# A change to a kernel

A Trainium2 kernel in Tile. Each change is traced through the code before it is run; then its result is given, and at the end why.

## The inputs

The reference program's inputs, by name, type and shape:

~~~text
L0_attn_x: float32 [4, 512, 128]
L0_attn_w_qkv: float32 [384, 128]
L0_attn_b_qkv: float32 [384]
L0_attn_w_out: float32 [128, 128]
L0_attn_b_out: float32 [128]
L0_ffn_Wg: float32 [128, 8]
L0_ffn_W1: float32 [8, 128, 256]
L0_ffn_b1: float32 [8, 256]
L0_ffn_W2: float32 [8, 256, 128]
L0_ffn_b2: float32 [8, 128]
L0_c: float32 [4, 128]
L0_wmod: float32 [128, 768]
L1_attn_Wq: float32 [128, 128]
L1_attn_Wk: float32 [128, 128]
L1_attn_Wv: float32 [128, 128]
L1_attn_Wo: float32 [128, 128]
L1_attn_bo: float32 [128]
L1_attn_betas: float32 [1, 4, 1, 1]
L1_attn_mem: float32 [4, 32, 32]
L1_attn_z: float32 [4, 32, 1]
L1_ffn_Wqkv: float32 [6, 128, 3072]
L1_ffn_q_scale: float32 [6, 64]
L1_ffn_k_scale: float32 [6, 64]
L1_ffn_Wo: float32 [6, 1024, 128]
L1_ffn_ln_g: float32 [6, 128]
L1_ffn_ln_b: float32 [6, 128]
L1_ffn_W1: float32 [6, 128, 682]
L1_ffn_b1: float32 [6, 682]
L1_ffn_W2: float32 [6, 341, 128]
L1_ffn_b2: float32 [6, 128]
L1_c: float32 [4, 128]
L1_wmod: float32 [128, 768]
~~~

## The kernel

This version passes the check below.

~~~python
from contextlib import ExitStack
import numpy as np
import concourse.bass as bass
import concourse.tile as tile
from concourse import mybir
from concourse._compat import with_exitstack
F32 = mybir.dt.float32
BF16 = mybir.dt.bfloat16
AF = mybir.ActivationFunctionType
ALU = mybir.AluOpType
AX = mybir.AxisListType
PSUM = bass.MemoryType.PSUM
B, S, D = 4, 512, 128
P = 128
NT = B * S
TB = S // P
H0, HD0 = 16, 8
KA = HD0 + 2
E, FH = 8, 256
H1, HD1 = 4, 32
DEPTH, HW, HDW, WIN = 6, 16, 64, 32
INNER = HW * HDW
NHP = HW // 2
DI = int(D * 4 * 2 / 3)
FCH = [(c * P, min(P, DI - c * P)) for c in range((DI + P - 1) // P)]
HALF = HDW // 2
GQ = 2 * WIN
GK = 3 * WIN
EPS = 1e-5
NEG = -1e30
@with_exitstack
def adaln_kernel(ctx: ExitStack, tc: tile.TileContext, a: dict):
    nc = tc.nc
    mm = nc.tensor.matmul
    tr = nc.tensor.transpose
    act = nc.scalar.activation
    vec, pool_e = nc.vector, nc.gpsimd
    const = ctx.enter_context(tc.tile_pool(name="const", bufs=1))
    state = ctx.enter_context(tc.tile_pool(name="state", bufs=1))
    ln = ctx.enter_context(tc.tile_pool(name="ln", bufs=2))
    def load(src, shape, name, pool=const, q=None, **kw):
        t = pool.tile(list(shape), F32, name=name, **kw)
        (q or nc.sync).dma_start(t, src)
        return t
    xT = [load(a["xT"][:, b * S : (b + 1) * S], [P, S], f"xT{b}", state) for b in range(B)]
    zT = [state.tile([P, S], F32, name=f"zT{b}") for b in range(B)]
    ident = load(a["ident"], [P, P], "ident")
    ident_b = const.tile([P, P], BF16, name="ident_b")
    vec.tensor_copy(ident_b, ident)
    cmask_b = const.tile([P, P], BF16, name="cmask_b")
    wmask_b = const.tile([P, 2, 4, GK], BF16, name="wmask_b")
    with tc.tile_pool(name="masks", bufs=1) as mp:
        vec.tensor_copy(cmask_b, load(a["cmask"], [P, P], "cmask_f", mp))
        pool_e.tensor_copy(wmask_b, load(a["wmask"], [P, 2, 4, GK], "wmask_f", mp))
    mean_w = const.tile([P, P], F32, name="mean_w")
    pool_e.memset(mean_w, 1.0 / D)
    ones_w = const.tile([P, P], F32, name="ones_w")
    pool_e.memset(ones_w, 1.0)
    mhalf = const.tile([P, 2 * HW], F32, name="mhalf")
    pool_e.memset(mhalf, -0.5)
    wl = ctx.enter_context(tc.tile_pool(name="wl", bufs=2))
    early = ctx.enter_context(ExitStack())
    w0 = early.enter_context(tc.tile_pool(name="w0", bufs=1))
    wa = early.enter_context(tc.tile_pool(name="wa", bufs=1))
    conds = [
        (load(a[f"c{n}T"], [P, B], f"cT{n}", wa), load(a[f"wmod{n}"], [P, 6 * D], f"wmod{n}", wa))
        for n in range(2)
    ]
    wqk = load(a["wqk0"], [P, 2, 4, P], "wqk0", w0)
    bqk = load(a["bqk0"], [P, 2, 4], "bqk0", w0)
    pos = load(a["pos0"], [P, 2, S], "pos0", w0, nc.scalar)
    wv = load(a["wv0"], [P, D], "wv0", w0)
    bv = w0.tile([P, D], F32, name="bv0")
    nc.sync.dma_start(bv, a["bv0"].broadcast_to([P, D]))
    wo0 = load(a["wo0"], [P, D], "wo0", w0)
    bo0 = load(a["bo0"], [P, 1], "bo0", w0)
    wg = load(a["wg"], [P, E], "wg", wa)
    ew1 = load(a["ew1"], [P, E, FH], "ew1", wa)
    ew2 = load(a["ew2"], [P, E, 2, D], "ew2", wa, nc.scalar)
    eb1 = load(a["eb1"], [P, E, 2], "eb1", wa)
    eb2 = load(a["eb2"], [E, D], "eb2", wa)
    sel = load(a["sel"], [E, E, P], "sel", wa)
    low = wa.tile([P, E, E], F32, name="low")
    nc.sync.dma_start(low, a["low"].broadcast_to([P, E, E]))
    wqkv1 = load(a["wqkv1"], [P, 3, D], "wqkv1", wa)
    wo1 = load(a["wo1"], [P, D], "wo1", wa)
    bo1 = load(a["bo1"], [P, 1], "bo1", wa)
    gb = wa.tile([P, H1], F32, name="gb1")
    nc.sync.dma_start(gb, a["betas"].broadcast_to([P, H1]))
    mz = wa.tile([P, D + H1], F32, name="mz")
    pool_e.memset(mz, 0.0)
    for h in range(H1):
        r = slice(h * HD1, (h + 1) * HD1)
        nc.sync.dma_start(mz[r, h * HD1 : (h + 1) * HD1], a["mem"][h])
        nc.sync.dma_start(mz[r, D + h : D + h + 1], a["z"][h])
    def load_layer(l):
        wqkv = load(a["Wqkv"][l], [P, 3 * INNER], "wqkv2", wl)
        wo = load(a["Wo"][l].rearrange("(h p) d -> p h d", p=P), [P, NHP, D], "wo2", wl)
        w1 = load(a["W1"][l], [P, 2 * DI], "w12", wl)
        w2 = wl.tile([P, len(FCH), D], F32, name="w22")
        for c, (r0, m) in enumerate(FCH):
            nc.sync.dma_start(w2[0:m, c, :], a["W2"][l, r0 : r0 + m, :])
        prm = load(a["prm"][l], [P, 9], "prm", wl)
        scl = wl.tile([P, 2, 2, HDW], F32, name="scl")
        for w, nm in enumerate(("q_scale", "k_scale")):
            row = a[nm][l : l + 1, :]
            nc.scalar.dma_start(scl[:, w, 0, :], row.broadcast_to([P, HDW]))
            nc.scalar.dma_start(scl[:, w, 1, 0:HALF], row[:, HALF:].broadcast_to([P, HALF]))
            nc.scalar.dma_start(scl[:, w, 1, HALF:], row[:, 0:HALF].broadcast_to([P, HALF]))
        return wqkv, wo, w1, w2, prm, scl
    layers = {0: load_layer(0)}
    rope = load(a["rope"], [P, 4, TB, HDW], "rope", const)
    def layernorm(src, ps, scale, bias, out):
        pm = ps.tile([P, S], F32, name="ln_ps", tag="small")
        mm(pm, mean_w, src, start=True, stop=True)
        xc = ln.tile([P, S], F32, name="ln_xc")
        vec.tensor_tensor(xc, src, pm, ALU.subtract)
        sq = ln.tile([P, S], F32, name="ln_sq")
        act(sq, xc, AF.Square)
        pv = ps.tile([P, S], F32, name="ln_ps", tag="small")
        for t in range(TB):
            mm(pv[:, t : t + 1], sq[:, t * P : (t + 1) * P], mean_w[:, 0:1], start=True, stop=True)
        rs = ln.tile([P, TB], F32, name="ln_rs")
        vec.tensor_scalar(rs, pv[:, 0:TB], EPS, None, ALU.add)
        rp = ln.tile([P, TB], F32, name="ln_rp")
        pool_e.tensor_tensor(rp, rs, mhalf[:, 0:TB], ALU.pow)
        dg = ln.tile([P, TB, P], F32, name="ln_dg")
        vec.tensor_tensor(
            dg,
            ident.unsqueeze(1).broadcast_to([P, TB, P]),
            rp.unsqueeze(2).broadcast_to([P, TB, P]),
            ALU.mult,
        )
        pb = ps.tile([P, S], F32, name="ln_ps", tag="small")
        mm(pb, ones_w, dg.rearrange("p t q -> p (t q)"), start=True, stop=True)
        xn = ln.tile([P, S], F32, name="ln_xn")
        vec.tensor_tensor(xn, xc, pb, ALU.mult)
        pool_e.tensor_scalar(out, xn, scale, bias, ALU.mult, ALU.add)
    def modulation(layer, ps):
        cT, wm = conds[layer]
        e = const.tile([P, B], F32, name=f"mod_e{layer}")
        act(e, cT, AF.Exp, scale=-1.0)
        vec.tensor_scalar(e, e, 1.0, None, ALU.add)
        vec.reciprocal(e, e)
        sl = const.tile([P, B], F32, name=f"mod_s{layer}")
        vec.tensor_tensor(sl, cT, e, ALU.mult)
        pm = ps.tile([P, S], F32, name="mod_ps", tag="small")
        for i in range(6):
            mm(pm[:, i * B : (i + 1) * B], wm[:, i * D : (i + 1) * D], sl, start=True, stop=True)
        mod = const.tile([P, 6, B], F32, name=f"mod{layer}")
        vec.tensor_copy(mod.rearrange("p s b -> p (s b)"), pm[:, 0 : 6 * B])
        for i in (1, 4):
            vec.tensor_scalar(mod[:, i, :], mod[:, i, :], 1.0, None, ALU.add)
        for i in (2, 5):
            g = mod[:, i, :]
            sg = const.tile([P, B], F32, name=f"mod_sg{layer}{i}")
            vec.tensor_scalar(sg, g, 0.0, 2.0, ALU.is_ge, ALU.mult)
            vec.tensor_scalar(sg, sg, -1.0, None, ALU.add)
            ab = const.tile([P, B], F32, name=f"mod_ab{layer}{i}")
            vec.scalar_tensor_tensor(ab, g, -1.0, g, ALU.mult, ALU.max)
            vec.tensor_scalar(ab, ab, 0.25, None, ALU.max)
            vec.tensor_tensor(g, sg, ab, ALU.mult)
        return mod
    def col(mod, i, b):
        return mod[:, i, b : b + 1]
    def pipeline(units, stages):
        last = max(lag for _, lag in stages)
        for i in range(len(units) + last):
            for f, lag in stages:
                if 0 <= i - lag < len(units):
                    f(units[i - lag])
    class Causal:
        def __init__(self, pools, qb, q, k, v, o, rs):
            self.ps_s, self.ps_t, self.work = pools
            self.qb, self.kl = qb, (qb + 1) * P
            self.q, self.k, self.v, self.o, self.rs = q, k, v, o, rs
        def scores(self):
            qb, kl = self.qb, self.kl
            s = self.ps_s.tile([P, S], F32, name="ca_s")
            mm(s[:, :kl], self.q, self.k[:, :kl], start=True, stop=False)
            mm(s[:, qb * P : kl], ident_b, cmask_b, start=False, stop=True)
            nm = self.work.tile([P, 1], F32, name="ca_nm", bufs=4)
            vec.reduce_max(nm, s[:, :kl], axis=AX.X, negate=True)
            self.p = self.work.tile([P, S], F32, name="ca_p", bufs=4)
            act(self.p[:, :kl], s[:, :kl], AF.Exp, bias=nm, accum_out=self.rs)
        def turn(self):
            kl = self.kl
            t = self.ps_t.tile([P, S], F32, name="ca_t")
            for kb in range(self.qb + 1):
                tr(t[:, kb * P : (kb + 1) * P], self.p[:, kb * P : (kb + 1) * P], ident)
            self.pt = self.work.tile([P, S], F32, name="ca_pt", bufs=3)
            vec.tensor_copy(self.pt[:, :kl], t[:, :kl])
        def values(self):
            for kb in range(self.qb + 1):
                mm(
                    self.o,
                    self.pt[:, kb * P : (kb + 1) * P],
                    self.v[:, kb, :],
                    start=(kb == 0),
                    stop=(kb == self.qb),
                )
    with ExitStack() as ph:
        io = ph.enter_context(tc.tile_pool(name="io0", bufs=2))
        work = ph.enter_context(tc.tile_pool(name="work0", bufs=2))
        ps = ph.enter_context(tc.tile_pool(name="ps0", bufs=1, space=PSUM))
        ps_s = ph.enter_context(tc.tile_pool(name="ps0s", bufs=3, space=PSUM))
        ps_t = ph.enter_context(tc.tile_pool(name="ps0t", bufs=2, space=PSUM))
        ps_o = ph.enter_context(tc.tile_pool(name="ps0o", bufs=2, space=PSUM))
        mod0 = modulation(0, ps)
        qks = (float(1.0 / np.sqrt(np.float32(HD0))), 1.0)
        bqs = w0.tile([P, 4], F32, name="bqs0")
        vec.tensor_scalar(bqs, bqk[:, 0, :], qks[0], None, ALU.mult)
        add = w0.tile([P, 2, 4, S], F32, name="add0")
        for w in range(2):
            for j in range(4):
                bc = bqs[:, j : j + 1] if w == 0 else bqk[:, 1, j : j + 1]
                pool_e.tensor_scalar(add[:, w, j, :], pos[:, w, :], bc, 1.0, ALU.add, ALU.mult)
        def project(b):
            hT = io.tile([P, S], F32, name="hT0")
            layernorm(xT[b], ps, col(mod0, 1, b), col(mod0, 0, b), hT)
            qk = io.tile([P, 2, 4, S], F32, name="qk0")
            for w in range(2):
                for j in range(4):
                    pp = ps.tile([P, S], F32, name="pp0", tag="small")
                    mm(pp, wqk[:, w, j, :], hT, start=True, stop=True)
                    vec.scalar_tensor_tensor(
                        qk[:, w, j, :], pp, qks[w], add[:, w, j, :], ALU.mult, ALU.add
                    )
            pv = ps.tile([P, S], F32, name="pv0", tag="small")
            for t in range(TB):
                mm(pv[:, t * P : (t + 1) * P], hT[:, t * P : (t + 1) * P], wv, start=True, stop=True)
            v = io.tile([P, TB, D], F32, name="v0")
            vec.tensor_tensor(
                v,
                pv.rearrange("p (t d) -> p t d", t=TB),
                bv.unsqueeze(1).broadcast_to([P, TB, D]),
                ALU.add,
            )
            return qk, v, io.tile([P, S], F32, name="oT0")
        def merge(b, qb, o, rs, oT):
            rr = work.tile([P, H0], F32, name="rr0", bufs=3)
            vec.reciprocal(rr, rs)
            on = work.tile([P, H0, HD0], F32, name="on0")
            vec.tensor_tensor(
                on,
                o.rearrange("p (h d) -> p h d", h=H0),
                rr.unsqueeze(2).broadcast_to([P, H0, HD0]),
                ALU.mult,
            )
            to = ps_t.tile([P, S], F32, name="ca_t")
            tr(to[:, 0:P], on.rearrange("p h d -> p (h d)"), ident)
            nc.scalar.copy(oT[:, qb * P : (qb + 1) * P], to[:, 0:P])
            if qb == TB - 1:
                py = ps.tile([P, S], F32, name="py0", tag="small")
                mm(py, wo0, oT, start=True, stop=True)
                y = io.tile([P, S], F32, name="y0", bufs=1)
                vec.tensor_scalar(y, py, bo0, col(mod0, 2, b), ALU.add, ALU.mult)
                pool_e.tensor_tensor(xT[b], xT[b], y, ALU.add)
        proj, outs = {0: project(0)}, {}
        def head0(unit):
            b, qb, h = unit
            if h == 0:
                outs[b, qb] = (
                    ps_o.tile([P, D], F32, name="o0"),
                    work.tile([P, H0], F32, name="rs0", bufs=3),
                )
                if qb == TB - 1 and b + 1 < B:
                    proj[b + 1] = project(b + 1)
            qk, v, _ = proj[b]
            o, rs = outs[b, qb]
            i, j = divmod(h, 4)
            g = slice(32 * i, 32 * i + KA)
            hd = slice(h * HD0, (h + 1) * HD0)
            heads[unit] = Causal(
                (ps_s, ps_t, work),
                qb,
                qk[g, 0, j, qb * P : (qb + 1) * P],
                qk[g, 1, j, :],
                v[:, :, hd],
                o[:, hd],
                rs[:, h : h + 1],
            )
            heads[unit].scores()
        def tail0(unit):
            b, qb, h = unit
            heads.pop(unit).values()
            if h == H0 - 1:
                merge(b, qb, *outs.pop((b, qb)), proj[b][2])
        heads = {}
        pipeline(
            [(b, qb, h) for b in range(B) for qb in range(TB) for h in range(H0)],
            [(head0, 0), (lambda unit: heads[unit].turn(), 2), (tail0, 3)],
        )
    with ExitStack() as ph:
        io = ph.enter_context(tc.tile_pool(name="io0f", bufs=2))
        work = ph.enter_context(tc.tile_pool(name="work0f", bufs=3))
        ps = ph.enter_context(tc.tile_pool(name="ps0f", bufs=2, space=PSUM))
        ps_h = ph.enter_context(tc.tile_pool(name="ps0h", bufs=2, space=PSUM))
        ps_b = ph.enter_context(tc.tile_pool(name="ps0b", bufs=2, space=PSUM))
        ps_o = ph.enter_context(tc.tile_pool(name="ps0fo", bufs=2, space=PSUM))
        for b in range(B):
            hT = io.tile([P, S], F32, name="hT0f")
            layernorm(xT[b], ps, col(mod0, 4, b), col(mod0, 3, b), hT)
            pl = ps.tile([P, S], F32, name="pl", tag="small")
            for t in range(TB):
                mm(pl[:, t * E : (t + 1) * E], hT[:, t * P : (t + 1) * P], wg, start=True, stop=True)
            pl3 = pl[:, 0 : TB * E].rearrange("p (t e) -> p t e", t=TB)
            nm = work.tile([P, TB], F32, name="r_nm")
            vec.reduce_max(nm, pl3, axis=AX.X, negate=True)
            ex = work.tile([P, TB, E], F32, name="r_ex")
            vec.tensor_tensor(ex, pl3, nm.unsqueeze(2).broadcast_to([P, TB, E]), ALU.add)
            act(ex, ex, AF.Exp)
            rank = work.tile([P, TB * E], F32, name="r_rank")
            cmp = work.tile([P, TB, E, E], F32, name="r_cmp")
            eq = work.tile([P, TB, E, E], F32, name="r_eq")
            for t in range(TB):
                other = ex[:, t, :].unsqueeze(1).broadcast_to([P, E, E])
                own = ex[:, t, :].unsqueeze(2).broadcast_to([P, E, E])
                vec.tensor_tensor(cmp[:, t], other, own, ALU.is_gt)
                vec.tensor_tensor(eq[:, t], other, own, ALU.is_equal)
                vec.tensor_tensor(eq[:, t], eq[:, t], low, ALU.mult)
            cf = cmp.rearrange("p t e f -> p (t e f)")
            vec.tensor_tensor(cf, cf, eq.rearrange("p t e f -> p (t e f)"), ALU.add)
            vec.reduce_sum(rank, cmp.rearrange("p t e f -> p (t e) f"), axis=AX.X)
            exf = ex.rearrange("p t e -> p (t e)")
            vec.scalar_tensor_tensor(exf, rank, 1.5, exf, ALU.is_lt, ALU.mult)
            sm = work.tile([P, TB], F32, name="r_sm")
            vec.reduce_sum(sm, ex, axis=AX.X)
            vec.reciprocal(sm, sm)
            vec.tensor_tensor(ex, ex, sm.unsqueeze(2).broadcast_to([P, TB, E]), ALU.mult)
            pt = ps.tile([P, S], F32, name="r_pt", tag="small")
            for t in range(TB):
                tr(pt[0:E, t * P : (t + 1) * P], ex[:, t, :], ident)
            sT = io.tile([E, S], F32, name="sT")
            nc.scalar.copy(sT, pt[0:E, :])
            po = ps_o.tile([P, S], F32, name="po")
            mm(po, eb2, sT, start=True, stop=False)
            for e in range(E):
                pb = ps_b.tile([P, S], F32, name="pb")
                mm(pb, sel[:, e, :], sT, start=True, stop=True)
                for c in range(2):
                    p1 = ps_h.tile([P, S], F32, name="p1")
                    mm(p1, ew1[:, e, c * P : (c + 1) * P], hT, start=True, stop=True)
                    h1 = work.tile([P, S], F32, name="h1")
                    act(h1, p1, AF.Relu, bias=eb1[:, e, c : c + 1])
                    hs = work.tile([P, S], F32, name="hs")
                    vec.tensor_tensor(hs, h1, pb, ALU.mult)
                    mm(po, ew2[:, e, c, :], hs, start=False, stop=(e == E - 1 and c == 1))
            vec.scalar_tensor_tensor(xT[b], po, col(mod0, 5, b), xT[b], ALU.mult, ALU.add)
    with ExitStack() as ph:
        io = ph.enter_context(tc.tile_pool(name="io1", bufs=2))
        work = ph.enter_context(tc.tile_pool(name="work1", bufs=2))
        ps = ph.enter_context(tc.tile_pool(name="ps1", bufs=1, space=PSUM))
        ps_s = ph.enter_context(tc.tile_pool(name="ps1s", bufs=2, space=PSUM))
        ps_t = ph.enter_context(tc.tile_pool(name="ps1t", bufs=2, space=PSUM))
        ps_o = ph.enter_context(tc.tile_pool(name="ps1o", bufs=2, space=PSUM))
        mod1 = modulation(1, ps)
        g1 = wa.tile([P, H1], F32, name="g1")
        act(g1, gb, AF.Exp, scale=-1.0)
        vec.tensor_scalar(g1, g1, 1.0, None, ALU.add)
        vec.reciprocal(g1, g1)
        g1c = wa.tile([P, H1], F32, name="g1c")
        vec.tensor_scalar(g1c, g1, -1.0, 1.0, ALU.mult, ALU.add)
        def project(b):
            hT = io.tile([P, S], F32, name="hT1")
            layernorm(xT[b], ps, col(mod1, 1, b), col(mod1, 0, b), hT)
            qk = io.tile([P, 2, S], F32, name="qk1")
            for w in range(2):
                pp = ps.tile([P, S], F32, name="pp1", tag="small")
                mm(pp, wqkv1[:, w, :], hT, start=True, stop=True)
                nc.scalar.copy(qk[:, w, :], pp)
            pv = ps.tile([P, S], F32, name="pv1", tag="small")
            for t in range(TB):
                ts = slice(t * P, (t + 1) * P)
                mm(pv[:, ts], hT[:, ts], wqkv1[:, 2, :], start=True, stop=True)
            v = io.tile([P, TB, D], F32, name="v1")
            vec.tensor_copy(v.rearrange("p t d -> p (t d)"), pv)
            sq = io.tile([P, S], F32, name="sq1")
            vec.tensor_scalar(sq, qk[:, 0, :], 0.0, None, ALU.min)
            act(sq, sq, AF.Exp)
            vec.scalar_tensor_tensor(sq, qk[:, 0, :], 0.0, sq, ALU.max, ALU.add)
            return qk, v, io.tile([P, S], F32, name="oT1"), sq
        def merge(b, qb, o, rs, oT, sq):
            pm = ps_o.tile([P, D + H1], F32, name="pm1", bufs=1)
            mm(pm, sq[:, qb * P : (qb + 1) * P], mz, start=True, stop=True)
            ra = work.tile([P, H1], F32, name="ra1")
            vec.reciprocal(ra, rs)
            vec.tensor_tensor(ra, ra, g1c, ALU.mult)
            rm = work.tile([P, H1], F32, name="rm1")
            vec.tensor_scalar(rm, pm[:, D : D + H1], 1e-6, None, ALU.add)
            vec.reciprocal(rm, rm)
            vec.tensor_tensor(rm, rm, g1, ALU.mult)
            oa = work.tile([P, H1, HD1], F32, name="oa1")
            vec.tensor_tensor(
                oa,
                o.rearrange("p (h d) -> p h d", h=H1),
                ra.unsqueeze(2).broadcast_to([P, H1, HD1]),
                ALU.mult,
            )
            om = work.tile([P, H1, HD1], F32, name="om1")
            vec.tensor_tensor(
                om,
                pm[:, 0:D].rearrange("p (h d) -> p h d", h=H1),
                rm.unsqueeze(2).broadcast_to([P, H1, HD1]),
                ALU.mult,
            )
            vec.tensor_tensor(oa, oa, om, ALU.add)
            to = ps_t.tile([P, S], F32, name="ca_t")
            tr(to[:, 0:P], oa.rearrange("p h d -> p (h d)"), ident)
            nc.scalar.copy(oT[:, qb * P : (qb + 1) * P], to[:, 0:P])
            if qb == TB - 1:
                py = ps.tile([P, S], F32, name="py1", tag="small")
                mm(py, wo1, oT, start=True, stop=True)
                y = io.tile([P, S], F32, name="y1")
                vec.tensor_scalar(y, py, bo1, col(mod1, 2, b), ALU.add, ALU.mult)
                pool_e.tensor_tensor(xT[b], xT[b], y, ALU.add)
                layernorm(xT[b], ps, col(mod1, 4, b), col(mod1, 3, b), zT[b])
        proj, outs = {0: project(0)}, {}
        def head1(unit):
            b, qb, h = unit
            if h == 0:
                outs[b, qb] = (
                    ps_o.tile([P, D], F32, name="o1"),
                    work.tile([P, H1], F32, name="rs1", bufs=3),
                )
                if qb == TB - 1 and b + 1 < B:
                    proj[b + 1] = project(b + 1)
            qk, v = proj[b][:2]
            o, rs = outs[b, qb]
            r = slice(h * HD1, (h + 1) * HD1)
            heads[unit] = Causal(
                (ps_s, ps_t, work),
                qb,
                qk[r, 0, qb * P : (qb + 1) * P],
                qk[r, 1, :],
                v[:, :, r],
                o[:, r],
                rs[:, h : h + 1],
            )
            heads[unit].scores()
        def tail1(unit):
            b, qb, h = unit
            heads.pop(unit).values()
            if h == H1 - 1:
                merge(b, qb, *outs.pop((b, qb)), *proj[b][2:])
        heads = {}
        pipeline(
            [(b, qb, h) for b in range(B) for qb in range(TB) for h in range(H1)],
            [(head1, 0), (lambda unit: heads[unit].turn(), 2), (tail1, 3)],
        )
    early.close()
    with ExitStack() as ph:
        qkp = ph.enter_context(tc.tile_pool(name="qkp", bufs=2))
        ktp = ph.enter_context(tc.tile_pool(name="ktp", bufs=3))
        work = ph.enter_context(tc.tile_pool(name="work2", bufs=2))
        att = ph.enter_context(tc.tile_pool(name="att", bufs=3))
        ps_a = ph.enter_context(tc.tile_pool(name="ps2a", bufs=2, space=PSUM))
        ps = ph.enter_context(tc.tile_pool(name="ps2", bufs=2, space=PSUM))
        ps_t = ph.enter_context(tc.tile_pool(name="ps2t", bufs=2, space=PSUM))
        for l in range(DEPTH):
            wqkv, wo, w1, w2, prm, scl = layers.pop(l)
            if l + 1 < DEPTH:
                layers[l + 1] = load_layer(l + 1)
            rt = wl.tile([P, 4, TB, HDW], F32, name="rt")
            for k in range(4):
                pool_e.tensor_tensor(
                    rt[:, k],
                    rope[:, k],
                    scl[:, k // 2, k % 2, :].unsqueeze(1).broadcast_to([P, TB, HDW]),
                    ALU.mult,
                )
            blocks = [(b, t) for b in range(B) for t in range(TB)]
            live, units = {}, {}
            def rotate(n, w):
                b, t = blocks[n]
                if w == 0:
                    d = live[n] = {"qr": [None, None]}
                    if t == 0:
                        xs = work.tile([P, WIN + S], F32, name="xs", tag="xs")
                        pool_e.memset(xs[:, 0 : WIN + 1], 0.0)
                        nc.scalar.copy(xs[0:64, WIN:], zT[b][0:64, :])
                        nc.scalar.copy(xs[64:P, WIN + 1 :], zT[b][64:P, 0 : S - 1])
                        d["xs"] = xs
                        d["oT"] = [work.tile([P, 4, S], F32, name="oT2", bufs=3) for _ in range(2)]
                    else:
                        d["xs"], d["oT"] = live[n - 1]["xs"], live[n - 1]["oT"]
                    d["ss"] = att.tile([P, 2 * HW], F32, name="ss")
                    d["rn"] = att.tile([P, 2 * HW], F32, name="rn")
                d = live[n]
                hs = slice(w * HW, (w + 1) * HW)
                ss, rn = d["ss"][:, hs], d["rn"][:, hs]
                lhs = d["xs"][:, WIN + t * P : WIN + (t + 1) * P]
                pq = ps_a.tile([P, 2, S], F32, name="pq", tag="pa")
                for c in range(2):
                    c0 = w * INNER + c * S
                    mm(pq[:, c, :], lhs, wqkv[:, c0 : c0 + S], start=True, stop=True)
                pqh = pq.rearrange("p c (h d) -> p (c h) d", d=HDW)
                t2 = work.tile([P, HW, HDW], F32, name="t2")
                act(t2, pqh, AF.Square)
                vec.reduce_sum(ss, t2, axis=AX.X)
                vec.tensor_scalar(ss, ss, 1e-24, None, ALU.max)
                pool_e.tensor_tensor(rn, ss, mhalf[:, hs], ALU.pow)
                qn = work.tile([P, HW, HDW], F32, name="qn")
                vec.tensor_tensor(qn, pqh, rn.unsqueeze(2).broadcast_to([P, HW, HDW]), ALU.mult)
                t1 = work.tile([P, HW, HDW], F32, name="t1")
                vec.tensor_tensor(
                    t1, qn, rt[:, 2 * w, t, :].unsqueeze(1).broadcast_to([P, HW, HDW]), ALU.mult
                )
                for lo, hi in ((0, HALF), (HALF, 0)):
                    pool_e.tensor_tensor(
                        t2[:, :, lo : lo + HALF],
                        qn[:, :, hi : hi + HALF],
                        rt[:, 2 * w + 1, t, lo : lo + HALF].unsqueeze(1).broadcast_to([P, HW, HALF]),
                        ALU.mult,
                    )
                pool_e.tensor_tensor(t1, t1, t2, ALU.add)
                d["qr"][w] = t1.rearrange("p h d -> p (h d)")
            def turn_qk(n):
                d = live[n]
                qT = qkp.tile([P, NHP, P], F32, name="qT")
                kT = ktp.tile([P, NHP, WIN + P], F32, name="kT")
                if blocks[n][1] == 0:
                    pool_e.memset(kT[:, :, 0:WIN], 0.0)
                else:
                    nc.scalar.copy(kT[:, :, 0:WIN], live[n - 1]["kT"][:, :, P : P + WIN])
                for w, dst in ((0, qT), (1, kT[:, :, WIN:])):
                    for u in range(2):
                        pt = ps_t.tile([P, 4, P], F32, name="pt2", tag="pt")
                        for x in range(4):
                            hp = 4 * u + x
                            tr(pt[:, x, :], d["qr"][w][:, hp * P : (hp + 1) * P], ident)
                        nc.scalar.copy(dst[:, 4 * u : 4 * u + 4, :], pt)
                d["qT"], d["kT"], d["v"] = qT, kT, [None, None]
            def project_v(n, g):
                d = live[n]
                k0 = blocks[n][1] * P + g * GQ
                pv = ps_a.tile([P, 2, S], F32, name="pv2", tag="pa")
                for c in range(2):
                    c0 = 2 * INNER + c * S
                    mm(pv[0:GK, c, :], d["xs"][:, k0 : k0 + GK], wqkv[:, c0 : c0 + S], start=True, stop=True)
                v = att.tile([GK, INNER], F32, name="v2", bufs=2)
                nc.scalar.copy(v, pv[0:GK].rearrange("p c n -> p (c n)"))
                d["v"][g] = v
            def local_scores(unit):
                n, g, u = unit
                if g == 0 and u == 0:
                    turn_qk(n)
                    if n + 1 < len(blocks):
                        rotate(n + 1, 0)
                if g == 1 and u == 0 and n + 1 < len(blocks):
                    rotate(n + 1, 1)
                d, q0 = live[n], g * GQ
                first = 1 if blocks[n][1] == 0 and g == 0 else 0
                s = ps.tile([P, 4, GK], F32, name="s2", tag="small")
                mm(s, ident_b, wmask_b[:, first], start=True, stop=False, skip_group_check=True)
                for x in range(4):
                    for h2 in range(2):
                        r = slice(64 * h2, 64 * h2 + 64)
                        mm(
                            s[r, x, :],
                            d["qT"][r, 4 * u + x, q0 : q0 + GQ],
                            d["kT"][r, 4 * u + x, q0 : q0 + GK],
                            start=False,
                            stop=(x == 3),
                            skip_group_check=True,
                        )
                nm = att.tile([P, 4], F32, name="nm2")
                vec.reduce_max(nm, s, axis=AX.X, negate=True)
                p = att.tile([P, 4, GK], F32, name="p2")
                sm = att.tile([P, 4], F32, name="sm2")
                for x in range(4):
                    act(p[:, x, :], s[:, x, :], AF.Exp, bias=nm[:, x : x + 1], accum_out=sm[:, x : x + 1])
                vec.reciprocal(sm, sm)
                vec.tensor_tensor(p, p, sm.unsqueeze(2).broadcast_to([P, 4, GK]), ALU.mult)
                units[unit] = p
            def local_turn(unit):
                n, g, u = unit
                if u == 0:
                    project_v(n, g)
                p = units[unit]
                pp = ps_t.tile([P, 4, P], F32, name="pp2", tag="pt")
                for x in range(4):
                    tr(pp[0:GK, x, :], p[:, x, :], ident)
                pT = att.tile([GK, 4, P], F32, name="pT2")
                vec.tensor_copy(pT, pp[0:GK])
                units[unit] = pT
            def local_values(unit):
                n, g, u = unit
                d, pT = live[n], units.pop(unit)
                b, t = blocks[n]
                k0 = t * P + g * GQ
                po = ps_t.tile([P, 4, GQ], F32, name="po2", tag="pt")
                for x in range(4):
                    for h2 in range(2):
                        h0 = (2 * (4 * u + x) + h2) * HDW
                        mm(
                            po[64 * h2 : 64 * h2 + 64, x, :],
                            d["v"][g][:, h0 : h0 + HDW],
                            pT[:, x, 64 * h2 : 64 * h2 + 64],
                            start=True,
                            stop=True,
                        )
                vec.tensor_copy(d["oT"][u][:, :, k0 : k0 + GQ], po)
                if t == TB - 1 and g == 1 and u == 1:
                    py = ps.tile([P, S], F32, name="py2", tag="small")
                    for hp in range(NHP):
                        mm(
                            py,
                            wo[:, hp, :],
                            d["oT"][hp // 4][:, hp % 4, :],
                            start=(hp == 0),
                            stop=(hp == NHP - 1),
                        )
                    vec.tensor_tensor(zT[b], zT[b], py, ALU.add)
            rotate(0, 0)
            rotate(0, 1)
            pipeline(
                [(n, g, u) for n in range(len(blocks)) for g in range(2) for u in range(2)],
                [(local_scores, 0), (local_turn, 1), (local_values, 2)],
            )
            def normed(b):
                xs = work.tile([P, S], F32, name="xsf", tag="xs")
                pool_e.memset(xs[64:P, 0:1], 0.0)
                nc.scalar.copy(xs[0:64, :], zT[b][0:64, :])
                nc.scalar.copy(xs[64:P, 1:], zT[b][64:P, 0 : S - 1])
                xn = work.tile([P, S], F32, name="xnf")
                layernorm(xs, ps, prm[:, 6:7], prm[:, 7:8], xn)
                live[b] = xn
            def feed(b):
                xn = live[b]
                py = ps_t.tile([P, S], F32, name="pyf", tag="pt")
                for c, (r0, m) in enumerate(FCH):
                    ph1 = ps_a.tile([P, 2, S], F32, name="phf", tag="pa")
                    for w in range(2):
                        mm(ph1[0:m, w, :], w1[:, w * DI + r0 : w * DI + r0 + m], xn, start=True, stop=True)
                    ge = work.tile([P, S], F32, name="ge")
                    act(ge[0:m], ph1[0:m, 1, :], AF.Gelu, bias=prm[0:m, 3 + c : 4 + c])
                    vec.scalar_tensor_tensor(
                        ge[0:m], ph1[0:m, 0, :], prm[0:m, c : c + 1], ge[0:m], ALU.add, ALU.mult
                    )
                    mm(py, w2[0:m, c, :], ge[0:m], start=(c == 0), stop=(c == len(FCH) - 1))
                vec.scalar_tensor_tensor(zT[b], py, prm[:, 8:9], zT[b], ALU.add, ALU.add)
            pipeline(list(range(B)), [(normed, 0), (feed, 1)])
        for b in range(B):
            vec.scalar_tensor_tensor(xT[b], zT[b], col(mod1, 5, b), xT[b], ALU.mult, ALU.add)
            nc.sync.dma_start(a["outT"][:, b * S : (b + 1) * S], xT[b])
def _constants():
    f = np.float32
    i, j = np.arange(P)[:, None], np.arange(P)[None, :]
    cmask = np.where(j <= i, 0.0, NEG).astype(f)
    q, k = (np.arange(P) % GQ)[:, None], np.arange(GK)[None, :]
    band = (q <= k) & (k <= q + WIN)
    wm = np.stack([np.where(band, 0.0, NEG), np.where(band & (k >= WIN), 0.0, NEG)], 1)
    wmask = np.broadcast_to(wm[:, :, None, :], (P, 2, 4, GK)).astype(f)
    pos = np.zeros((P, 2, S), f)
    t = np.arange(S, dtype=f)
    for g in range(4):
        pos[32 * g + HD0, 0], pos[32 * g + HD0 + 1, 0] = 1.0, -t
        pos[32 * g + HD0, 1], pos[32 * g + HD0 + 1, 1] = t, 1.0
    sel = np.zeros((E, E, P), f)
    sel[np.arange(E), np.arange(E)] = 1.0
    low = (np.arange(E)[None, :] < np.arange(E)[:, None]).astype(f)[None]
    half = np.arange(0, HDW, 2, dtype=f)
    inv_freq = (f(1.0) / f(10000.0) ** (half / f(HDW))).astype(f)
    fr = (t[:, None] * inv_freq[None, :]).astype(f)
    fr = np.concatenate([fr, fr], -1)
    base = ((half + f(0.4 * HDW)) / f(1.4 * HDW)).astype(f)
    power = ((t - f(S // 2)) / f(WIN // 2)).astype(f)
    sc = (base[None, :] ** power[:, None]).astype(f)
    sc = np.concatenate([sc, sc], -1)
    sign = np.where(np.arange(HDW) < HDW // 2, f(-1.0), f(1.0))
    tabs = [np.cos(fr) * sc * f(8.0), np.sin(fr) * sign * sc * f(8.0), np.cos(fr) / sc, np.sin(fr) * sign / sc]
    rope = np.stack([x.astype(f).reshape(TB, P, HDW).transpose(1, 0, 2) for x in tabs], 1)
    return {"ident": np.eye(P, dtype=f), "cmask": cmask, "wmask": wmask, "pos0": pos, "sel": sel, "low": low, "rope": rope}
def _layout(i):
    f = np.float32
    o = _constants()
    o["xT"] = i["L0_attn_x"].reshape(NT, D).T
    for n in range(2):
        o[f"c{n}T"] = i[f"L{n}_c"].T
        o[f"wmod{n}"] = i[f"L{n}_wmod"]
    w, bq = i["L0_attn_w_qkv"], i["L0_attn_b_qkv"]
    wqk, bqk = np.zeros((D, 2, 4, P), f), np.zeros((P, 2, 4), f)
    for x in range(2):
        for h in range(H0):
            g, j = divmod(h, 4)
            r = slice(x * D + h * HD0, x * D + (h + 1) * HD0)
            wqk[:, x, j, 32 * g : 32 * g + HD0] = w[r].T
            bqk[32 * g : 32 * g + HD0, x, j] = bq[r]
    o["wqk0"], o["bqk0"] = wqk, bqk
    o["wv0"], o["bv0"] = w[2 * D :].T, bq[None, 2 * D :]
    o["wo0"], o["bo0"] = i["L0_attn_w_out"].T, i["L0_attn_b_out"][:, None]
    o["wg"] = i["L0_ffn_Wg"]
    o["ew1"] = i["L0_ffn_W1"].transpose(1, 0, 2)
    o["ew2"] = i["L0_ffn_W2"].reshape(E, 2, P, D).transpose(2, 0, 1, 3)
    o["eb1"] = i["L0_ffn_b1"].reshape(E, 2, P).transpose(2, 0, 1)
    o["eb2"] = i["L0_ffn_b2"]
    o["wqkv1"] = np.stack([i[f"L1_attn_W{x}"].T for x in "qkv"], 1)
    o["wo1"], o["bo1"] = i["L1_attn_Wo"].T, i["L1_attn_bo"][:, None]
    o["betas"], o["mem"], o["z"] = i["L1_attn_betas"].reshape(1, H1), i["L1_attn_mem"], i["L1_attn_z"]
    for n in ("Wqkv", "q_scale", "k_scale", "Wo", "W1", "W2"):
        o[n] = i[f"L1_ffn_{n}"]
    prm = np.zeros((DEPTH, P, 9), f)
    for c, (r0, m) in enumerate(FCH):
        prm[:, :m, c] = i["L1_ffn_b1"][:, r0 : r0 + m]
        prm[:, :m, 3 + c] = i["L1_ffn_b1"][:, DI + r0 : DI + r0 + m]
    prm[:, :, 6], prm[:, :, 7], prm[:, :, 8] = i["L1_ffn_ln_g"], i["L1_ffn_ln_b"], i["L1_ffn_b2"]
    o["prm"] = prm
    return {k: np.ascontiguousarray(v) for k, v in o.items()}
def kernel(**inputs):
    import concourse.bacc as bacc
    from concourse.bass_utils import run_bass_kernel_spmd
    arrays = _layout({k: np.asarray(v) for k, v in inputs.items()})
    nc = bacc.Bacc("TRN2", target_bir_lowering=False, num_devices=1)
    args = {
        k: nc.dram_tensor(f"in_{k}_dram", v.shape, mybir.dt.from_np(v.dtype), kind="ExternalInput").ap()
        for k, v in arrays.items()
    }
    args["outT"] = nc.dram_tensor("out_0_dram", (D, NT), F32, kind="ExternalOutput").ap()
    with tile.TileContext(nc) as tc:
        adaln_kernel(tc, args)
    r = run_bass_kernel_spmd(nc, [{f"in_{k}_dram": v for k, v in arrays.items()}], core_ids=[0])
    return np.ascontiguousarray(r.results[0]["out_0_dram"].T).reshape(B, S, D)
~~~

## The check

Each version is built for the chip and then run in the instruction-level simulator with its race detector on. The run must end, and the outputs must be finite and agree with the reference within bounds. A version can fail by a data race, a semaphore race, a deadlock, NaN or inf, wrong values, a read of memory that it has not written, or a refusal by the build. The simulator fills memory that was never written with NaN and refuses most reads of bytes that still belong to an earlier tile. Tile gives a tile its slot at its first write; tiles of one tag take their slots in the order in which the code first writes them, while other ready work may be reordered; a deadlock over slots is found when the kernel is built.

## Change 1, to the kernel above

~~~diff
--- before.py
+++ after.py
@@ -58,7 +58,7 @@
     pool_e.memset(ones_w, 1.0)
     mhalf = const.tile([P, 2 * HW], F32, name="mhalf")
     pool_e.memset(mhalf, -0.5)
-    wl = ctx.enter_context(tc.tile_pool(name="wl", bufs=2))
+    wls = [ctx.enter_context(tc.tile_pool(name="wl0", bufs=1))]
     early = ctx.enter_context(ExitStack())
     w0 = early.enter_context(tc.tile_pool(name="w0", bufs=1))
     wa = early.enter_context(tc.tile_pool(name="wa", bufs=1))
@@ -94,6 +94,7 @@
         nc.sync.dma_start(mz[r, h * HD1 : (h + 1) * HD1], a["mem"][h])
         nc.sync.dma_start(mz[r, D + h : D + h + 1], a["z"][h])
     def load_layer(l):
+        wl = wls[l % 2]
         wqkv = load(a["Wqkv"][l], [P, 3 * INNER], "wqkv2", wl)
         wo = load(a["Wo"][l].rearrange("(h p) d -> p h d", p=P), [P, NHP, D], "wo2", wl)
         w1 = load(a["W1"][l], [P, 2 * DI], "w12", wl)
@@ -204,8 +205,7 @@
         work = ph.enter_context(tc.tile_pool(name="work0", bufs=2))
         ps = ph.enter_context(tc.tile_pool(name="ps0", bufs=1, space=PSUM))
         ps_s = ph.enter_context(tc.tile_pool(name="ps0s", bufs=3, space=PSUM))
-        ps_t = ph.enter_context(tc.tile_pool(name="ps0t", bufs=2, space=PSUM))
-        ps_o = ph.enter_context(tc.tile_pool(name="ps0o", bufs=2, space=PSUM))
+        ps_o = ph.enter_context(tc.tile_pool(name="ps0o", bufs=1, space=PSUM))
         mod0 = modulation(0, ps)
         qks = (float(1.0 / np.sqrt(np.float32(HD0))), 1.0)
         bqs = w0.tile([P, 4], F32, name="bqs0")
@@ -219,8 +219,8 @@
             hT = io.tile([P, S], F32, name="hT0")
             layernorm(xT[b], ps, col(mod0, 1, b), col(mod0, 0, b), hT)
             qk = io.tile([P, 2, 4, S], F32, name="qk0")
-            for w in range(2):
-                for j in range(4):
+            for j in range(4):
+                for w in range(2):
                     pp = ps.tile([P, S], F32, name="pp0", tag="small")
                     mm(pp, wqk[:, w, j, :], hT, start=True, stop=True)
                     vec.scalar_tensor_tensor(
@@ -229,67 +229,110 @@
             pv = ps.tile([P, S], F32, name="pv0", tag="small")
             for t in range(TB):
                 mm(pv[:, t * P : (t + 1) * P], hT[:, t * P : (t + 1) * P], wv, start=True, stop=True)
-            v = io.tile([P, TB, D], F32, name="v0")
-            vec.tensor_tensor(
-                v,
-                pv.rearrange("p (t d) -> p t d", t=TB),
-                bv.unsqueeze(1).broadcast_to([P, TB, D]),
-                ALU.add,
-            )
-            return qk, v, io.tile([P, S], F32, name="oT0")
-        def merge(b, qb, o, rs, oT):
-            rr = work.tile([P, H0], F32, name="rr0", bufs=3)
-            vec.reciprocal(rr, rs)
-            on = work.tile([P, H0, HD0], F32, name="on0")
-            vec.tensor_tensor(
-                on,
-                o.rearrange("p (h d) -> p h d", h=H0),
-                rr.unsqueeze(2).broadcast_to([P, H0, HD0]),
-                ALU.mult,
-            )
-            to = ps_t.tile([P, S], F32, name="ca_t")
-            tr(to[:, 0:P], on.rearrange("p h d -> p (h d)"), ident)
-            nc.scalar.copy(oT[:, qb * P : (qb + 1) * P], to[:, 0:P])
-            if qb == TB - 1:
-                py = ps.tile([P, S], F32, name="py0", tag="small")
-                mm(py, wo0, oT, start=True, stop=True)
-                y = io.tile([P, S], F32, name="y0", bufs=1)
-                vec.tensor_scalar(y, py, bo0, col(mod0, 2, b), ALU.add, ALU.mult)
-                pool_e.tensor_tensor(xT[b], xT[b], y, ALU.add)
-        proj, outs = {0: project(0)}, {}
-        def head0(unit):
-            b, qb, h = unit
-            if h == 0:
-                outs[b, qb] = (
-                    ps_o.tile([P, D], F32, name="o0"),
-                    work.tile([P, H0], F32, name="rs0", bufs=3),
+            v = io.tile([P, TB, H0 + 3, HD0 + 1], F32, name="v0")
+            pool_e.memset(v[:, :, H0:, :], 0.0)
+            pool_e.memset(v[:, :, 0:H0, HD0 : HD0 + 1], 1.0)
+            for t in range(TB):
+                vec.tensor_tensor(
+                    v[:, t, 0:H0, 0:HD0],
+                    pv[:, t * P : (t + 1) * P].rearrange("p (h d) -> p h d", h=H0),
+                    bv.rearrange("p (h d) -> p h d", h=H0),
+                    ALU.add,
                 )
-                if qb == TB - 1 and b + 1 < B:
-                    proj[b + 1] = project(b + 1)
-            qk, v, _ = proj[b]
-            o, rs = outs[b, qb]
-            i, j = divmod(h, 4)
-            g = slice(32 * i, 32 * i + KA)
-            hd = slice(h * HD0, (h + 1) * HD0)
-            heads[unit] = Causal(
-                (ps_s, ps_t, work),
-                qb,
-                qk[g, 0, j, qb * P : (qb + 1) * P],
-                qk[g, 1, j, :],
-                v[:, :, hd],
-                o[:, hd],
-                rs[:, h : h + 1],
-            )
-            heads[unit].scores()
-        def tail0(unit):
-            b, qb, h = unit
-            heads.pop(unit).values()
-            if h == H0 - 1:
-                merge(b, qb, *outs.pop((b, qb)), proj[b][2])
-        heads = {}
+            v = v.rearrange("p t h d -> p t (h d)")
+            return qk, v
+        proj, peak, sums = {}, {}, {}
+        def maxima(unit):
+            b, j = unit
+            if b not in proj:
+                proj[b] = project(b)
+            qk = proj[b][0]
+            nm = work.tile([P, 4, TB], F32, name="nm0", bufs=3)
+            for qb in range(TB):
+                kl = (qb + 1) * P
+                for gp in range(2):
+                    s = ps_s.tile([P, 2, S], F32, name="s0", tag="s")
+                    for x in range(2):
+                        r = slice(32 * (2 * gp + x), 32 * (2 * gp + x) + 32)
+                        mm(s[:, x, :kl], qk[r, 0, j, qb * P : kl], qk[r, 1, j, :kl], start=True, stop=False)
+                    for x in range(2):
+                        mm(s[:, x, qb * P : kl], ident_b, cmask_b, start=False, stop=True)
+                    vec.reduce_max(nm[:, 2 * gp : 2 * gp + 2, qb], s[:, :, :kl], axis=AX.X, negate=True)
+            peak[unit] = nm
+        def shift(unit):
+            b, j = unit
+            pt = ps.tile([P, S], F32, name="nt0", tag="small")
+            tr(pt[0 : 4 * TB, 0:P], peak.pop(unit).rearrange("p g t -> p (g t)"), ident)
+            nt = work.tile([4 * TB, P], F32, name="ntS", bufs=2)
+            vec.tensor_copy(nt, pt[0 : 4 * TB, 0:P])
+            qk = proj[b][0]
+            for g in range(4):
+                nc.sync.dma_start(
+                    qk[32 * g + KA : 32 * g + KA + 1, 0, j, :].rearrange("p (t q) -> p t q", t=TB),
+                    nt[g * TB : (g + 1) * TB, :],
+                )
+        def outputs(unit):
+            b, j = unit
+            qk, v = proj[b]
+            o = ps_o.tile([P, S], F32, name="o0")
+            for kb in range(TB):
+                k0 = kb * P
+                n = S - k0
+                for gp in range(2):
+                    s = ps_s.tile([P, 2, S], F32, name="s0", tag="s")
+                    for x in range(2):
+                        r = slice(32 * (2 * gp + x), 32 * (2 * gp + x) + 32)
+                        mm(s[:, x, :n], qk[r, 1, j, k0 : k0 + P], qk[r, 0, j, k0:], start=True, stop=True)
+                    p = work.tile([P, 2, S], F32, name="p0", bufs=3)
+                    act(p[:, :, :n], s[:, :, :n], AF.Exp)
+                    pool_e.affine_select(
+                        p[:, :, 0:P],
+                        p[:, :, 0:P],
+                        pattern=[[0, 2], [1, P]],
+                        compare_op=ALU.is_ge,
+                        fill=0.0,
+                        base=0,
+                        channel_multiplier=-1,
+                    )
+                    for x in range(2):
+                        g = 2 * gp + x
+                        mm(
+                            o[32 * g : 32 * g + 32, k0:],
+                            v[:, kb, (4 * g + j) * (HD0 + 1) : (4 * g + j) * (HD0 + 1) + 32],
+                            p[:, x, :n],
+                            start=(kb == 0),
+                            stop=(kb == TB - 1),
+                            skip_group_check=True,
+                        )
+            oS = work.tile([P, S], F32, name="oS0", bufs=4)
+            vec.tensor_copy(oS, o)
+            sums[unit] = oS
+            if j == 3:
+                merge(b)
+        def merge(b):
+            os_ = [sums.pop((b, j)) for j in range(4)]
+            oT = work.tile([P, S], F32, name="oT0", bufs=1)
+            for t in range(TB):
+                ts = slice(t * P, (t + 1) * P)
+                pt = ps.tile([P, 4, P], F32, name="ot0", tag="small")
+                for j in range(4):
+                    tr(pt[:, j, :], os_[j][:, ts], ident)
+                pg = pt.rearrange("p j (g e) -> p g j e", g=4)
+                rr = work.tile([P, 4, 4, 1], F32, name="rr0")
+                vec.reciprocal(rr, pg[:, :, :, HD0 : HD0 + 1])
+                on = work.tile([P, 4, 4, HD0], F32, name="on0")
+                vec.tensor_tensor(on, pg[:, :, :, 0:HD0], rr.broadcast_to([P, 4, 4, HD0]), ALU.mult)
+                to = ps.tile([P, S], F32, name="to0", tag="small")
+                tr(to[:, 0:P], on.rearrange("p g j d -> p (g j d)"), ident)
+                nc.scalar.copy(oT[:, ts], to[:, 0:P])
+            py = ps.tile([P, S], F32, name="py0", tag="small")
+            mm(py, wo0, oT, start=True, stop=True)
+            y = io.tile([P, S], F32, name="y0", bufs=1)
+            vec.tensor_scalar(y, py, bo0, col(mod0, 2, b), ALU.add, ALU.mult)
+            pool_e.tensor_tensor(xT[b], xT[b], y, ALU.add)
         pipeline(
-            [(b, qb, h) for b in range(B) for qb in range(TB) for h in range(H0)],
-            [(head0, 0), (lambda unit: heads[unit].turn(), 2), (tail0, 3)],
+            [(b, j) for b in range(B) for j in range(4)],
+            [(maxima, 0), (shift, 0), (outputs, 2)],
         )
     with ExitStack() as ph:
         io = ph.enter_context(tc.tile_pool(name="io0f", bufs=2))
@@ -450,6 +493,7 @@
         )
     early.close()
     with ExitStack() as ph:
+        wls.append(ph.enter_context(tc.tile_pool(name="wl1", bufs=1)))
         qkp = ph.enter_context(tc.tile_pool(name="qkp", bufs=2))
         ktp = ph.enter_context(tc.tile_pool(name="ktp", bufs=3))
         work = ph.enter_context(tc.tile_pool(name="work2", bufs=2))
@@ -461,7 +505,7 @@
             wqkv, wo, w1, w2, prm, scl = layers.pop(l)
             if l + 1 < DEPTH:
                 layers[l + 1] = load_layer(l + 1)
-            rt = wl.tile([P, 4, TB, HDW], F32, name="rt")
+            rt = wls[l % 2].tile([P, 4, TB, HDW], F32, name="rt")
             for k in range(4):
                 pool_e.tensor_tensor(
                     rt[:, k],
@@ -657,6 +701,7 @@
     for g in range(4):
         pos[32 * g + HD0, 0], pos[32 * g + HD0 + 1, 0] = 1.0, -t
         pos[32 * g + HD0, 1], pos[32 * g + HD0 + 1, 1] = t, 1.0
+        pos[32 * g + KA, 1] = 1.0
     sel = np.zeros((E, E, P), f)
     sel[np.arange(E), np.arange(E)] = 1.0
     low = (np.arange(E)[None, :] < np.arange(E)[:, None]).astype(f)[None]
~~~

### Trace

1. The hunks, in order.
 - `wl` (bufs=2) becomes the list `wls`, starting with pool `wl0` (bufs=1). `load_layer` and `rt` index `wls[l % 2]`.
 - Phase 0 drops the PSUM pool `ps0t`, and `ps0o` goes to bufs=1.
 - The `project` loop order becomes j, then w. `v0` becomes [P, 4, 19, 9], with zeros and ones written by memset. `oT0` moves to `work`.
 - `head0`, `tail0` and the old `merge` give way to `maxima`, `shift`, `outputs` and a new `merge`. New tags are `s`, `o0`, `nm0`, `ntS`, `p0`, `oS0`, `oT0`, `rr0` and `on0`.
 - `wl1` is appended in the last phase.
 - `pos0` gains a 1.0 in row KA of the k side.

2. Weight pools. `load_layer(0)` uses `wls[0]` before `wl1` exists. At l=0 of the last phase, `wls.append` has already run, so `load_layer(1)` finds `wls[1]`. At l=1, layer 2 takes the single slots of `wl0`; every reader of layer 0 stands earlier in the code, and nothing in layer 0 needs layer 2. The last trip, l=5, loads nothing and puts `rt` in `wl1`. No cycle of slots forms.

3. Space. Per partition one layer takes 12288+4096+2728+1536+36+1024+4096 bytes, about 25.8 KB. Phases 0 to 2 now hold one copy instead of two. In phase 0 `p0` takes 12 KiB, `oS0` 8 KiB and `oT0` 2 KiB, while the old `ca_p`, `ca_pt` and `io` `oT0` leave; the net growth is smaller than the 25.8 KB freed. PSUM: `small` takes 1 bank, `s0` is [P,2,512] fp32 or 2 banks times 3, and `o0` takes 1, which is exactly 8 banks.

4. Is any row of `qk` unwritten when `maxima` reads 32 rows instead of 10? `wqk` has zero columns beyond row 8 of each group, and the vector operation writes all 128 partitions as `pp*qks + add`. Before `shift`, q row 10 is 0 and k row 10 is 1, so the product adds nothing. Rows 11 to 31 are zero. The maxima are right, and no memory is unwritten.

5. `maxima`, qb=0: `kl`=128. Two row tiles (partitions 0–31, 32–63) write `s[:,0]` and `s[:,1]`, different banks, followed by the bf16 mask in each. At qb=3, `kl`=512 fills each bank and the mask covers columns 384–511. Each bank has its own start, so no bits of another group are cleared. `reduce_max` yields [P,2] for `nm[:, 2gp:2gp+2, qb]`. All 16 columns of `nm` are written before the transpose.

6. `shift`. The transpose gives row g*4+t, and the DMA moves four rows of 128 to one partition, 32g+10, viewed as [1,4,128]. The element counts agree at 512. The source is [4,128], one rank lower; the printed lines do not settle whether the builder compares ranks. Tile orders this write after the reads in `maxima` and before those in `outputs`, since both name slices of the same tile.

7. `outputs`, accumulation. Head 4g+j starts at column 9*(4g+j); for head 15 that is 135 to 167, inside 171, and the pad is zeroed. The four g write quadrants 32g of one bank. At kb=0 the start covers all 512 columns of its own quadrant. The Trainium skill's PSUM page states that the clear reaches only the bank and the quadrants written, so the four starts do not disturb each other. Later kb accumulate on `k0:`; at kb=3 that is 384–511. Column tiles may share a bank. This place holds.

8. `outputs`, the values of `p`. `s[k,q]` for the diagonal block now holds all 128x128 pairs, without the mask: `mm(s[:, x, :n], qk[r, 1, j, k0 : k0 + P], qk[r, 0, j, k0:], start=True, stop=True)`. Can the exponent become too large where k > q? The position rows give 1·t_k + (−t_q)·1, a slope of one for every head. Row 10 adds minus the causal maximum of q. For kb=0, q=0, k=127, the causal maximum is the score of key 0, q0·k0 with no position term. The argument is q0·k127 − q0·k0 + 127. The fp32 limit for exp is about 88.7. Unless the content terms differ by −38, `act(p[:, :, :n], s[:, :, :n], AF.Exp)` writes +inf. The same happens in all four diagonal blocks, in 4 batches and 16 heads, for offsets of roughly 89 to 127.

9. Does the inf reach the output? `affine_select` has iota q − k with `is_ge`, and `fill=0.0` replaces the entries with k > q. It is a selection, not a product, so 0·inf does not arise, and the values matmul reads the filled tile. Its operand is SBUF, legal for GpSimd, and the pattern [[0,2],[1,128]] matches the slice. Columns 128 and on have k < q, with arguments at or below about 0. The outputs stay finite, but the tile `p0` holds inf between the activation and the selection. In the old code every score passed the −1e30 mask before the exponential, so no such inf existed.

10. `merge`. `oS` row 32g+e transposes to column 32g+e. `pg` reads e=0..7 as values and e=8 as the sum, which contains the maximum's term of about 1 and so is positive. `on` is ordered g, j, d, which is head 4g+j. `small` has one slot: `ot0` is released after `on`, before `to0` takes it. `oS0` has four slots for four j, and all four are released by `merge(b)` before `outputs((b+1,0))` writes. No deadlock.

11. Pipeline. Unit 4(b+1) calls `project(b+1)` while (b,2) and (b,3) are still due; `qk0` and `v0` have two slots. `project(b+2)` comes at trip 4b+8, after `outputs((b,3))` at trip 4b+5. `xT[b]` is updated after its own projection only. `y0` with one slot is serial.

12. Weighing. Slots, banks, indices and ordering hold. The rank of the `shift` DMA is a smaller doubt about the build. The overflow in step 8 is met on every schedule, in the first diagonal block. The later selection keeps it out of the outputs, so the verdict depends on non-finite values on the way being refused, which the check's list of NaN or inf suggests. The forecast is an inf from the unmasked exponential, with a pass as the close alternative.

Verdict before the run: it produces NaN or inf (chance of passing: 45 in 100).

### Result

The version produced NaN or inf.

~~~text
NonfiniteError: dt.float32@s0_471_set:[[1024, 128], [1, 1024]]_acted has 1495 nonfinite elements, 1.140594482421875%
~~~

## Trying a fix

Step 8 found it. The activation in `outputs` that reads an `s0` tile leaves 1495 nonfinite of 128·1024 elements, close to 2·780 pairs at offsets 89 to 127 in two heads. The repair here masks the diagonal block before `AF.Exp`; selection afterwards is too late.

~~~diff
--- before.py
+++ after.py
@@ -283,5 +283,7 @@
                     for x in range(2):
                         r = slice(32 * (2 * gp + x), 32 * (2 * gp + x) + 32)
-                        mm(s[:, x, :n], qk[r, 1, j, k0 : k0 + P], qk[r, 0, j, k0:], start=True, stop=True)
+                        mm(s[:, x, :n], qk[r, 1, j, k0 : k0 + P], qk[r, 0, j, k0:], start=True, stop=False)
+                    for x in range(2):
+                        mm(s[:, x, 0:P], cmask_b, ident_b, start=False, stop=True)
                     p = work.tile([P, 2, S], F32, name="p0", bufs=3)
                     act(p[:, :, :n], s[:, :, :n], AF.Exp)
~~~

With `cmask_b` stationary and `ident_b` moving, the product is the transposed mask: -1e30 where k > q, 0 elsewhere. The exponential then gives 0 there, and arguments elsewhere stay near or below 0. Each half has its own bank, and the accumulation has the same form as in `maxima`; no tile or space is added. A fault in the later selection, the values matmul or `merge` may have been hidden, a modest risk. Chance of passing: 88 in 100.

The patched version passed the check.

The run confirms that masking before `AF.Exp` removes the refused values, and that the selection, the values matmul and `merge` hid no further fault from this check; it was not run on a chip. The patch cures the overflow and keeps the change's layout. It gives up the unmasked exponential: each half gains a mask matmul, and `affine_select` now only rewrites zeros.

## Why change 1 failed

The check refuses a nonfinite result of an activation, even one that a later selection would replace; the rule comes from the message and the arithmetic of the code. In the first kernel `cmask_b` was added to the diagonal block before the exponential, so no masked-out pair could overflow.

On a chip, `fill=0.0` would likely replace these infs before the values matmul, so probably only the checker objects. This was not run.

The trace in hindsight. The forecast was right. Step 8 decided it, with the slope of one and the maximum taken over causal keys. Step 9 placed the inf correctly, between the activation and the selection; its claim that the outputs stay finite was not run. Two side remarks are inexact, and nothing rests on them: step 1 lists `o0`, `rr0` and `on0` among the new tags, though the first kernel already had them in its pools, and step 9 says that every old score passed the mask, though `mm(s[:, qb * P : kl], ident_b, cmask_b, start=False, stop=True)` covered only the diagonal block, the one block with pairs to mask. The recounts agree: 25804 bytes per layer, 8 PSUM banks, column 167 inside 171. The rank doubt about the `shift` DMA in step 6 is settled for this build, since the failing program ran as far as `outputs` and the patched version keeps that DMA. Step 12 left open whether the check refuses an inf that is later replaced; the message shows that it does for this activation's result.

To carry over. When a causal mask moves from before the exponential to after it, bound the exponent of the masked-out pairs too, position term included, because the subtracted maximum covers only the kept pairs.
